# A change to a kernel

A Trainium2 kernel in raw Bass. Each change is traced through the code before it is run; then its result is given, and at the end why.

## The inputs

The reference program's inputs, by name, type and shape:

~~~text
x: float32 [8, 256, 256]
ctx_1024: float32 [8, 256, 256]
mask_1x1xSxS2_ik0: int32 [1, 1, 256, 256]
L0_xattn_Wq: float32 [256, 256]
L0_xattn_bq: float32 [256]
L0_xattn_Wk: float32 [256, 256]
L0_xattn_bk: float32 [256]
L0_xattn_Wv: float32 [256, 256]
L0_xattn_bv: float32 [256]
L0_xattn_Wo: float32 [256, 256]
L0_xattn_bo: float32 [256]
L0_ffn_gate_w: float32 [256, 8]
L0_ffn_w1: float32 [8, 256, 512]
L0_ffn_b1: float32 [8, 512]
L0_ffn_ln1_g: float32 [8, 512]
L0_ffn_ln1_b: float32 [8, 512]
L0_ffn_w2: float32 [8, 512, 256]
L0_ffn_b2: float32 [8, 256]
L0_ffn_ln_g: float32 [256]
L0_ffn_ln_b: float32 [256]
L1_xattn_Wq: float32 [256, 256]
L1_xattn_Wk: float32 [256, 256]
L1_xattn_Wv: float32 [256, 256]
L1_xattn_Wu: float32 [256, 256]
L1_xattn_bu: float32 [256]
L1_ffn_wg: float32 [32, 256]
L1_ffn_w1: float32 [32, 256, 256]
L1_ffn_w2: float32 [32, 256, 256]
L1_ffn_w3: float32 [32, 256, 256]
L1_ffn_sw1: float32 [256, 256]
L1_ffn_sw2: float32 [256, 256]
L1_ffn_sw3: float32 [256, 256]
~~~

## The kernel

This version passes the check below. Parts that the changes do not touch are left out, as marked.

~~~python
import numpy as np
import concourse.bass as bass
from concourse import mybir
from contextlib import ExitStack
fp32 = mybir.dt.float32
fp32r = mybir.dt.float32r
bf16 = mybir.dt.bfloat16
int32 = mybir.dt.int32
ALU = mybir.AluOpType
ACT = mybir.ActivationFunctionType
AX = mybir.AxisListType
P = 128
B, S, D = 8, 256, 256
N = B * S
NT = N // P
TB = S // P
KT = D // P
H, DH = 16, 16
HV = 32
# ... lines 20 to 26 stand in the diff
CHOOSE = 10
TILES0 = N * K0 // P + E0 - 1 + 1
E1, K1, H1 = 32, 4, 256
G1, LG1 = 8, 4
GE1 = E1 // G1
HT1 = H1 // P
CAP = int(1.25 * N * K1 / E1)
SLOTS1 = E1 * CAP
SLOT_TILES = [(s, min(P, CAP - s)) for s in range(0, CAP, P)]
class Program:
    def __init__(self, nc, dram):
        self.nc = nc
        self.dram = dram
        self.sems = {}
        self.stack = ExitStack()
        self.lasting = ExitStack()
        self.top = 16640
        self.limit = 229344
    def sem(self, name):
        if name not in self.sems:
            self.sems[name] = self.stack.enter_context(self.nc.semaphore(name))
        return self.sems[name]
    def pool_dma_sem(self, name):
        return self.lasting.enter_context(self.nc.semaphore(name))
    def renew_semaphores(self):
        sems = list(self.sems.values())
        def clear(engine, n):
            for sem in sems[n::5]:
                engine.sem_clear(sem)
        with self.nc.Block() as block:
            @block.sync
            def _(sp):
                clear(sp, 0)
            @block.tensor
            def _(pe):
                clear(pe, 1)
            @block.scalar
            def _(act):
                clear(act, 2)
            @block.vector
            def _(dve):
                clear(dve, 3)
            @block.gpsimd
            def _(pool):
                clear(pool, 4)
        self.stack.close()
        self.sems = {}
    def sb(self, name, shape, dtype):
        size = int(np.prod(shape[1:])) * (2 if dtype == bf16 else 4)
        at = self.top
        self.top = (at + size + 31) // 32 * 32
        assert self.top <= self.limit, (name, self.top)
        return self.nc.alloc_sbuf_tensor_at(name, shape, dtype, offset=at)
    def scratch(self, name, shape, dtype):
        return self.nc.dram_tensor(name, shape, dtype, kind="Internal").ap()
def across_partitions(ap, n):
    return bass.AP(ap.tensor, ap.offset, [[0, P], [1, n]])
def load_constants(p):
    nc, d = p.nc, p.dram
    c = {}
    c["x"] = p.sb("x_res", [P, NT, D], fp32)
    for l in (0, 1):
        for w in ("q", "k", "v", "o"):
            c[f"w{w}{l}"] = p.sb(f"w{w}{l}", [P, KT, D], fp32)
    for n in ("bq0", "bk0"):
        c[n] = p.sb(n, [P, KT], fp32)
    for n in ("bv0", "bo0", "bo1"):
        c[n] = p.sb(n, [P, D], fp32)
    c["ident"] = p.sb("ident", [P, P], fp32)
    c["identb"] = p.sb("identb", [P, P], bf16)
    c["mask_qk"] = p.sb("mask_qk", [P, TB, S], bf16)
    c["mask_kq"] = p.sb("mask_kq", [P, TB, S], bf16)
    c["minus_half"] = p.sb("minus_half", [P, NT], fp32)
    c["zero_row"] = p.sb("zero_row", [P, D], fp32)
    c["stats"] = p.sb("x_stats", [P, NT, 6], fp32)
    c["kv_loaded"], c["x_loaded"], made = p.sem("kv_weights_loaded"), p.sem("x_loaded"), p.sem("constants_made")
    ident_zero = p.sem("identity_zeroed")
    with nc.Block() as block:
        @block.sync
        def _(sp):
# ... lines 107 to 125 left out
class KeysAndValues:
# ... lines 127 to 149 left out
    def begin_dve(self, dve):
        for u in (0, 1):
            self.nc.vector.memset(self.vv[u][:, :, :, DH:DH + 1], 1.0).then_inc(self.ones, 1)
            self.nc.vector.memset(self.vv[u][:, :, :, DH + 1:HV], 0.0).then_inc(self.ones, 1)
# ... lines 154 to 193 left out
    def low(self, dve, b, u):
# ... lines 195 to 206 left out
        for t in range(TB):
            heads = self.ps_v[u][:, t].rearrange("p (h e) -> p h e", h=H)
            if self.l == 0:
                ins = nc.vector.tensor_tensor(self.vv[u][:, t, :, 0:DH], heads,
                                              c["bv0"][:].rearrange("p (h e) -> p h e", h=H), ALU.add)
            else:
                ins = nc.vector.tensor_copy(self.vv[u][:, t, :, 0:DH], heads)
# ... lines 214 to 313 left out
def first_projections(p, c):
# ... lines 315 to 321 left out
    with nc.Block() as block:
# ... lines 323 to 351 left out
        def _(dve):
            kv.begin_dve(dve)
            q.begin_dve(dve)
            dve.wait_ge(c["x_loaded"], 16)
            for t in range(NT):
                nc.vector.bn_stats(c["stats"][:, t], c["x"][:, t]).then_inc(x_stats, 1)
            dve.wait_ge(x_stats, NT)
            q.aggregate(dve, range(NT))
            dve.wait_ge(q_loaded, 32)
            nc.vector.tensor_scalar(c["wq0"][:], c["wq0"][:], DH ** -0.5, None, ALU.mult).then_inc(scaled, 1)
            nc.vector.tensor_scalar(c["bq0"][:], c["bq0"][:], DH ** -0.5, None, ALU.mult).then_inc(scaled, 1)
            dve.wait_ge(scaled, 2)
            dve.wait_ge(q.rstd_done, 1)
            in_steps(dve, B, [(0, on(dve, q.norm)), (0, on(dve, kv.low)), (2, on(dve, q.low))])
            dve.wait_ge(rest_loaded, 16 * 9)
            for n, m in enumerate(("mask_qk", "mask_kq")):
                nc.vector.tensor_scalar(c[m][:], raw[:, n], 0, NEG, ALU.is_equal, ALU.mult).then_inc(scaled, 1)
            nc.vector.tensor_scalar(c["wq1"][:], c["wq1"][:], D ** -0.5, None, ALU.mult).then_inc(scaled, 1)
            dve.wait_ge(scaled, 5)
    q.psum.close()
    kv.psum.close()
def attention(p, c, l, R, fill):
    nc = p.nc
    masked = l == 0
    start = p.top
    KS = [p.sb(f"k_stack{l}{u}", [STACK, H, S], fp32r) for u in (0, 1)]
    QS = [p.sb(f"q_stack{l}{u}", [STACK, H, S], fp32r) for u in (0, 1)]
    V = [p.sb(f"v{l}{u}", [P, TB, H, HV], fp32) for u in (0, 1)]
    NMAX = [p.sb(f"neg_max{l}{u}", [P, TB, H], fp32) for u in (0, 1)]
    MT = p.sb(f"neg_max_t{l}", [H, 2, S], fp32r)
    NP = 4
    PT = p.sb(f"probs{l}", [P, NP, TB, S], fp32)
    VT = p.sb(f"mixed_t{l}", [P, 2, S], fp32)
    RINV = p.sb(f"rinv{l}", [P, TB, H], fp32)
    O = p.sb(f"attn{l}", [P, TB, D], fp32)
    OT = p.sb(f"attn_t{l}", [P, KT, S], fp32)
    p.top = start
    psum = ExitStack()
    ps_s = [psum.enter_context(nc.psum_tensor(f"ps_s{l}{u}", [P, 2, S], fp32)) for u in (0, 1)]
    ps_p = [psum.enter_context(nc.psum_tensor(f"ps_p{l}{u}", [P, TB, S], fp32)) for u in (0, 1)]
    ps_v = psum.enter_context(nc.psum_tensor(f"ps_vt{l}", [P, 512], fp32))
    ps_o = psum.enter_context(nc.psum_tensor(f"ps_o{l}", [P, TB, 512], fp32))
    ps_m = psum.enter_context(nc.psum_tensor(f"ps_m{l}", [P, 512], fp32))
    ps_y = ps_o[:, 0].rearrange("p (t d) -> p t d", t=TB)
    md = p.scratch(f"md{l}", [B, 2, H, S], fp32)
    X = c["x"]
    first_set, stacks_set = p.sem(f"first_stacks_set{l}"), p.sem(f"stacks_set{l}")
    loaded = [[p.sem(f"kqv_loaded{l}{u}{part}") for part in (0, 1)] for u in (0, 1)]
    scored = p.sem(f"scored{l}")
    reduced = p.sem(f"max_reduced{l}")
    max_turned = p.sem(f"max_turned{l}")
    max_split = p.sem(f"max_split{l}")
    max_stored, max_loaded = p.sem(f"max_stored{l}"), p.sem(f"max_loaded{l}")
    shifted = p.sem(f"scores_shifted{l}")
    probs_done = p.sem(f"probs_done{l}")
    mixed = p.sem(f"values_mixed{l}")
    o_scaled, o_turned, ot_copied = p.sem(f"o_scaled{l}"), p.sem(f"o_turned{l}"), p.sem(f"ot_copied{l}")
    vt_copied, vt_turned = p.sem(f"vt_copied{l}"), p.sem(f"vt_turned{l}")
    y_done, x_added, bias_added = p.sem(f"y_done{l}"), p.sem(f"x_added{l}"), p.sem(f"bias_added{l}")
    LOADS = 7 * 16
    HH = H // 2
    G = H // HQ
    UNITS = (1, 1, 2, 1, 2, 1, 2, 2, 2, 2, 0, 0, 0, 0, 0, 0)
    assert sum(UNITS) == H and sum(UNITS[:6]) == HH
    TURN_MAXIMA = 10
    TURN_MIXED = {10: 0, 12: 1, 14: 2}
    TURN_LAST, NORMALISE, TURN_O, COPY_O, PROJECT, ADD = 1, 2, 5, 6, 7, 8
    R_TURN, R_COPY, R_LOGITS, R_EXP, R_NORM, R_COUNT, R_PLACE = 0, 1, 2, 4, 12, 14, 14
    R_CHOOSE = {6: (0,), 7: (1, 2), 8: (3, 4), 9: (5, 6), 10: (7, 8), 11: (9,)}
    def units(h):
        return range(sum(UNITS[:h]), sum(UNITS[:h + 1]))
    def exists(b, ahead):
        return not isinstance(b, int) or 0 <= b + ahead < B
    def each_batch(engine, f):
        f(0, 0)
        f(1, 1)
        with engine.Fori(0, B // 2 - 2) as i:
            f(i * 2 + 2, 0)
            f(i * 2 + 3, 1)
        f(B - 2, 0)
        f(B - 1, 1)
    with nc.Block() as block:
# ... lines 434 to 444 stand in the diff
                if exists(b, -2) and l == 1:
                    R.keep_turned(pool, b - 2)
                if exists(b, 0):
                    for t in range(TB):
                        at = X[:, bass.ds(b * TB + t, 1), :].rearrange("p o d -> p (o d)")
                        nc.gpsimd.tensor_tensor(at, at, c[f"bo{l}"][:], ALU.add).then_inc(bias_added, 1)
                if exists(b, -1):
                    R.invert(pool, b - 1)
                    if l == 0:
                        R.keep_xn(pool, b - 1, 1 - u)
                if exists(b, -2) and l == 1:
                    R.scatter(pool, b - 2, u)
            each_batch(pool, batch)
            batch(B, 0)
            if l == 1:
                R.keep_turned(pool, B - 1)
                pool.wait_ge(R.xt_kept, B + 1)
            else:
                pool.wait_ge(R.xn_kept, B + 2)
        @block.sync
        def _(sp):
            def load(b, u, part):
                sp.wait_ge(mixed, b * H + (part + 1) * HH)
                heads = slice(part * HH, (part + 1) * HH)
                for name, buf, parts in (("kd", KS[u], (0, 1, 0)), ("qd", QS[u], (0, 0, 1))):
                    for row, hl in enumerate(parts):
                        src = c[f"{name}{l}"][hl, :, bass.ds(b * S, S)].rearrange("(h e) t -> e h t", h=H)
                        sp.dma_start(buf[row * DH:(row + 1) * DH, heads].bitcast(fp32), src[:, heads])\
                            .then_inc(loaded[u][part], 16)
                sp.dma_start(V[u][:, :, heads],
                             c[f"vd{l}"][bass.ds(b * S, S), :].rearrange("(t p) (h e) -> p t h e", p=P, h=H)[:, :, heads])\
                    .then_inc(loaded[u][part], 16)
            def maxima(b, u):
                sp.wait_ge(max_split, b * 2 + 2)
                sp.dma_start(md[bass.ds(b, 1)].rearrange("o a h t -> h (o a) t"), MT[:].bitcast(fp32)).then_inc(max_stored, 16)
                sp.wait_ge(max_stored, b * 16 + 16)
# ... lines 481 to 487 stand in the diff
            load(1, 1, 0)
            maxima(0, 0)
            def batch(b, u):
                if exists(b, 1):
                    load(b + 1, 1 - u, 1)
                if exists(b, 2):
                    load(b + 2, u, 0)
                if exists(b, 1):
                    maxima(b + 1, 1 - u)
                if fill:
                    fill(sp, b)
            each_batch(sp, batch)
            if fill:
                sp.wait_ge(c["filled"], B * c["FILLS"] * 16)
        @block.tensor
        def _(pe):
            pe.sem_inc(mixed, 2 * H)
            pe.sem_inc(vt_turned, 2)
            def score(b, u, n):
                if n % HH == 0:
                    pe.wait_ge(loaded[u][n // HH], (use_of(b, u) + 1) * LOADS)
                pe.wait_ge(reduced, b * H + n + 1)
# ... lines 510 to 516 stand in the diff
                last.then_inc(scored, 1)
            def turn_maxima(b, u):
                pe.wait_ge(reduced, b * H + H + 2)
                for qt in range(TB):
                    last = nc.tensor.transpose(ps_m[0:H, qt * P:(qt + 1) * P], NMAX[u][:, qt], c["ident"][:])
                last.then_inc(max_turned, 1)
            def shift(b, u, h):
                pe.wait_ge(probs_done, b * H + h + 1)
                for kt in range(TB):
                    last = nc.tensor.matmul(ps_p[h % 2][:, kt], KS[u][:, h, kt * P:(kt + 1) * P], QS[u][:, h],
                                            start=True, stop=not masked)
                    if masked:
                        last = nc.tensor.matmul(ps_p[h % 2][:, kt], c["identb"][:], c["mask_kq"][:, kt],
                                                start=False, stop=True)
                last.then_inc(shifted, 1)
            def mix(b, u, h):
                pe.wait_ge(probs_done, b * H + h + 3)
                if h % HQ == 0:
                    pe.wait_ge(vt_copied, b * G + h // HQ + 1)
                rows = ps_v[h % HQ * HV:(h % HQ + 1) * HV, 0:S]
                for kt in range(TB):
                    last = nc.tensor.matmul(rows, V[u][:, kt, h], PT[:, h % NP, kt], start=kt == 0, stop=kt == TB - 1)
                last.then_inc(mixed, 1)
            def turn_mixed(b, g):
                pe.wait_ge(vt_copied, b * G + g + 2)
                if g == 0:
                    pe.wait_ge(o_scaled, b + 1)
                    pe.wait_ge(x_added, b + 1)
                for qt in range(TB):
                    last = nc.tensor.transpose(ps_o[:, qt, g * P:(g + 1) * P], VT[:, g % 2, qt * P:(qt + 1) * P], c["ident"][:])
                last.then_inc(vt_turned, 1)
            def turn_o(b):
                pe.wait_ge(o_scaled, b + 2)
                if isinstance(b, int) and b == 0:
                    pe.wait_ge(max_split, b * 2 + 4)
                for k in range(KT):
                    for t in range(TB):
                        last = nc.tensor.transpose(ps_m[:, k * S + t * P:k * S + (t + 1) * P], O[:, t, k * P:(k + 1) * P],
                                                   c["ident"][:])
                last.then_inc(o_turned, 1)
            def project(b):
                pe.wait_ge(ot_copied, b + 1)
                for t in range(TB):
                    for k in range(KT):
                        last = nc.tensor.matmul(ps_y[:, t], OT[:, k, t * P:(t + 1) * P], c[f"wo{l}"][:, k],
                                                start=k == 0, stop=k == KT - 1)
                last.then_inc(y_done, 1)
            R.begin_pe(pe)
            for n in range(H):
                score(0, 0, n)
            turn_maxima(0, 0)
            pe.wait_ge(stacks_set, 4)
            def batch(b, u):
                pe.wait_ge(max_loaded, b * 16 + 16)
                for h in range(H):
                    shift(b, u, h)
                    if exists(b, 1):
                        for n in units(h):
                            score(b + 1, 1 - u, n)
                    if h >= 1:
                        mix(b, u, h - 1)
                    elif exists(b, -1):
                        mix(b - 1, 1 - u, H - 1)
                    if exists(b, 1) and h == TURN_MAXIMA:
                        turn_maxima(b + 1, 1 - u)
                    if exists(b, -2):
                        if h == R_TURN:
                            R.turn(pe, b - 2, u, ps_m)
                        if h == R_LOGITS:
                            R.logits(pe, b - 2, ps_m)
                        if h == R_COUNT:
                            if exists(b, 1):
                                pe.wait_ge(max_split, b * 2 + 4)
                            R.count(pe, b - 2, ps_m)
                    if exists(b, -1):
                        if h == TURN_LAST:
                            turn_mixed(b - 1, G - 1)
                        if h == TURN_O:
                            if exists(b, -2):
                                pe.wait_ge(R.exp_done, b * TB)
                            turn_o(b - 1)
                        if h == PROJECT:
                            project(b - 1)
                    if h in TURN_MIXED:
                        turn_mixed(b, TURN_MIXED[h])
            each_batch(pe, batch)
            mix(B - 1, (B - 1) % 2, H - 1)
            turn_mixed(B - 1, G - 1)
            R.turn(pe, B - 2, 0, ps_m)
            R.logits(pe, B - 2, ps_m)
            pe.wait_ge(R.exp_done, B * TB)
            turn_o(B - 1)
            project(B - 1)
            R.count(pe, B - 2, ps_m)
            R.turn(pe, B - 1, 1, ps_m)
            R.logits(pe, B - 1, ps_m)
            pe.wait_ge(R.exp_done, (B + 1) * TB)
            R.count(pe, B - 1, ps_m)
        @block.vector
        def _(dve):
            dve.sem_inc(reduced, 2)
            dve.sem_inc(o_scaled, 1)
            dve.sem_inc(x_added, 1)
            def reduce(b, u, n):
                dve.wait_ge(scored, b * H + n + 1)
                hp = 2 * (n // 2)
                nc.vector.tensor_reduce(NMAX[u][:, n % 2, hp:hp + 2], ps_s[n % 2][:], AX.X, ALU.max,
                                        negate=True).then_inc(reduced, 1)
            def split_maxima(b):
                dve.wait_ge(max_turned, b + 1)
                if exists(b, -1):
                    dve.wait_ge(max_stored, b * 16)
                rows = ps_m[0:H, 0:S]
                nc.vector.tensor_copy(MT[:, 0], rows).then_inc(max_split, 1)
                dve.wait_ge(max_split, b * 2 + 1)
                nc.vector.tensor_tensor(MT[:, 1], rows, MT[:, 0].bitcast(fp32), ALU.subtract).then_inc(max_split, 1)
            sums = ps_o[:].rearrange("p t (h e) -> p t h e", h=H)
            def invert(b):
                dve.wait_ge(vt_turned, (b + 1) * G + 2)
                nc.vector.reciprocal(RINV[:], sums[:, :, :, DH]).then_inc(rinv_done, 1)
            def normalise(b, t):
                dve.wait_ge(rinv_done, b + 1)
                ins = nc.vector.tensor_tensor(O[:, t].rearrange("p (h e) -> p h e", h=H), sums[:, t, :, 0:DH],
                                              RINV[:, t].unsqueeze(2).broadcast_to([P, H, DH]), ALU.mult)
                if t == TB - 1:
                    ins.then_inc(o_scaled, 1)
            def add(b):
                dve.wait_ge(bias_added, b * TB + TB)
                dve.wait_ge(y_done, b + 1)
                at = X[:, bass.ds(b * TB, TB), :]
                nc.vector.tensor_tensor(at, ps_y[:], at, ALU.add).then_inc(x_added, 1)
            def stats(b, t):
                dve.wait_ge(x_added, b + 2)
                R.stats(dve, b, t)
            rinv_done = p.sem(f"rinv_done{l}")
            R.begin_dve(dve)
            nc.vector.memset(KS[0][32:64].bitcast(fp32), 0.0).then_inc(first_set, 1)
# ... lines 654 to 743 left out
    last = n // unroll
# ... lines 745 to 759 left out
    c["before"] = p.sb("before", [P, P], bf16)
# ... lines 761 to 786 left out
class Routing:
# ... lines 788 to 895 left out
    def turn(self, pe, r, u, bank):
        pe.wait_ge(self.xn_done, r + 2)
        pe.wait_ge(self.places_read, r + 1)
        for t in range(TB):
            for k in range(KT):
                last = self.nc.tensor.transpose(bank[:, k * S + t * P:k * S + (t + 1) * P], self.xn[u][:, t, k * P:(k + 1) * P],
                                                self.c["ident"][:])
        last.then_inc(self.xt_turned, 1)
    def copy_turned(self, act, r, bank):
# ... lines 905 to 908 left out
        self.nc.scalar.activation(self.xnt[:].rearrange("p k t -> p (k t)"), bank[:], ACT.Copy).then_inc(self.xt_copied, 1)
# ... lines 910 to 912 left out
    def logits(self, pe, r, bank):
        pe.wait_ge(self.xt_copied, r + 1)
        for t in range(TB):
            for k in range(KT):
                last = self.nc.tensor.matmul(bank[:, t * self.E:(t + 1) * self.E], self.xnt[:, k, t * P:(t + 1) * P],
                                             self.gate[:, k], start=k == 0, stop=k == KT - 1)
        last.then_inc(self.logits_done, 1)
    def top(self, dve, r, bank):
        dve.wait_ge(self.logits_done, r + 2)
        dve.wait_ge(self.exp_done, r * TB + TB)
        self.nc.vector.tensor_reduce(self.ntop[:], bank[:, 0:TB * self.E].rearrange("p (t e) -> p t e", t=TB), AX.X, ALU.max,
                                     negate=True).then_inc(self.top_done, 1)
    def exp(self, act, r, bank):
        act.wait_ge(self.top_done, r + 1)
        act.wait_ge(self.step, (r + 1) * self.STEPS)
        for t in range(TB):
            self.nc.scalar.activation(self.ex[:, t], bank[:, t * self.E:(t + 1) * self.E], ACT.Exp,
# ... lines 930 to 1021 left out
    def count(self, pe, r, bank):
        nc, E = self.nc, self.E
        pe.wait_ge(self.chosen, r + 1)
        nc.tensor.matmul(bank[:, 0:TB * E], self.c["before"][:], self.M[:].rearrange("p t e -> p (t e)"), start=True, stop=False)
        for t in range(TB - 1):
            nc.tensor.matmul(bank[:, (t + 1) * E:TB * E].rearrange("p (t e) -> p t e", e=E), self.c["ones"][:],
                             self.M[:, t:t + 1].broadcast_to([P, TB - 1 - t, E]), start=False, stop=t == TB - 2)
        for t in range(TB):
            last = nc.tensor.matmul(bank[:, TB * E:(TB + 1) * E], self.c["ones"][:], self.M[:, t], start=t == 0, stop=t == TB - 1)
        last.then_inc(self.counted, 1)
    def place(self, dve, r, u, bank):
# ... lines 1033 to 1037 left out
        then(nc.vector.tensor_tensor(self.where[:], bank[:, 0:TB * E].rearrange("p (t e) -> p t e", t=TB),
                                     self.carry[:].unsqueeze(1).broadcast_to([P, TB, E]), ALU.add))
        ready()
        nc.vector.tensor_tensor(self.carry[:], self.carry[:], bank[:, TB * E:(TB + 1) * E], ALU.add)\
# ... lines 1042 to 1741 left out
~~~

## The check

Each version is built for the chip and then run in the instruction-level simulator with its race detector on. The run must end, and the outputs must be finite and agree with the reference within bounds. A version can fail by a data race, a semaphore race, a deadlock, NaN or inf, wrong values, a read of memory that it has not written, or a refusal by the build. The simulator fills memory that was never written with NaN and refuses most reads of bytes that still belong to an earlier tile.

## Change 1, to the kernel above

~~~diff
--- before.py
+++ after.py
@@ -20,7 +20,8 @@
 HQ = P // HV
 NEG = -float(2 ** 100)
 EPS = 1e-5
-ROW_MAX = 64
+ROW_PAD = 64
+ROW_MAX = ROW_PAD + 1
 STACK = ROW_MAX + 2
 E0, K0, H0 = 8, 2, 512
 HT0 = H0 // P
@@ -434,11 +435,13 @@
         @block.gpsimd
         def _(pool):
             nc.gpsimd.memset(QS[0][32:64].bitcast(fp32), 0.0).then_inc(first_set, 1)
-            nc.gpsimd.memset(KS[0][ROW_MAX:STACK].bitcast(fp32), 1.0).then_inc(stacks_set, 1)
+            nc.gpsimd.memset(QS[0][ROW_PAD:STACK].bitcast(fp32), 0.0).then_inc(first_set, 1)
+            nc.gpsimd.memset(KS[0][ROW_PAD:STACK].bitcast(fp32), 1.0).then_inc(first_set, 1)
             nc.gpsimd.memset(QS[1][32:64].bitcast(fp32), 0.0).then_inc(stacks_set, 1)
+            nc.gpsimd.memset(QS[1][ROW_PAD:STACK].bitcast(fp32), 0.0).then_inc(stacks_set, 1)
             nc.gpsimd.memset(KS[1][32:64].bitcast(fp32), 0.0).then_inc(stacks_set, 1)
-            nc.gpsimd.memset(KS[1][ROW_MAX:STACK].bitcast(fp32), 1.0).then_inc(stacks_set, 1)
-            pool.wait_ge(first_set, 2)
+            nc.gpsimd.memset(KS[1][ROW_PAD:STACK].bitcast(fp32), 1.0).then_inc(stacks_set, 1)
+            pool.wait_ge(first_set, 4)
             pool.wait_ge(stacks_set, 4)
             R.begin_pool(pool)
             def batch(b, u):
@@ -481,7 +484,7 @@
                 sp.dma_start(QS[u][ROW_MAX:STACK].rearrange("a h t -> a (h t)").bitcast(fp32),
                              md[bass.ds(b, 1)].rearrange("o a h t -> (o a) (h t)")).then_inc(max_loaded, 16)
             sp.dma_start(R.gate[:], p.dram[f"m{l}_gate_w"]).then_inc(R.gate_loaded, 16)
-            sp.wait_ge(first_set, 2)
+            sp.wait_ge(first_set, 4)
             load(0, 0, 0)
             load(0, 0, 1)
             sp.wait_ge(stacks_set, 4)
@@ -510,7 +513,7 @@
                 bank, qt = ps_s[n % 2], n % 2
                 for j in (0, 1):
                     h = 2 * (n // 2) + j
-                    last = nc.tensor.matmul(bank[:, j], QS[u][0:3 * DH, h, qt * P:(qt + 1) * P], KS[u][0:3 * DH, h],
+                    last = nc.tensor.matmul(bank[:, j], QS[u][0:ROW_PAD + 1, h, qt * P:(qt + 1) * P], KS[u][0:ROW_PAD + 1, h],
                                             start=True, stop=not masked)
                     if masked:
                         last = nc.tensor.matmul(bank[:, j], c["identb"][:], c["mask_qk"][:, qt], start=False, stop=True)
~~~

### Trace

1. The hunks in order.
 - Constants: `ROW_PAD = 64` is new, `ROW_MAX` becomes 65 and `STACK` becomes 67. `KS` and `QS` gain a partition; their bytes per partition stay the same.
 - Pool prologue: there are seven memsets instead of four. `QS[0]` and `QS[1]` rows 64:67 are set to 0, and `KS[0]` and `KS[1]` rows 64:67 to 1. The `KS[0]` one moves from `stacks_set` to `first_set`, and the Pool wait rises from `first_set` 2 to 4.
 - SP: the maxima DMA, written with `ROW_MAX:STACK`, lands on rows 65:67. The wait on `first_set` becomes 4.
 - PE `score`: the operands become rows 0:65 instead of 0:48.

2. Row map. `load` writes rows 0:16, 16:32 and 32:48 with `parts` (0,1,0) for `KS` and (0,0,1) for `QS`. The memsets on 32:64 leave rows 48:64 at zero. Row 64 is 0 in `QS` and 1 in `KS`. Rows 65 and 66 are 1 in `KS` and carry the two maxima halves in `QS`. `md` has 2 in its second dimension and 67 - 65 = 2, so the DMA shapes agree.

3. Does `first_set` reach 4? DVE gives one with `nc.vector.memset(KS[0][32:64]...).then_inc(first_set, 1)`. Pool gives `QS[0][32:64]`, `QS[0][64:67]` and `KS[0][64:67]`. The total is 4. The old total was DVE plus one Pool increment, which agrees with the old wait for 2. The new wait needs every increment, so no subset of increments from two engines can satisfy it.

4. Does `stacks_set` reach 4? The increments are `QS[1][32:64]`, `QS[1][64:67]`, `KS[1][32:64]` and `KS[1][64:67]`, which make 4. The old four were `KS[0][64:66]`, `QS[1][32:64]`, `KS[1][32:64]` and `KS[1][64:66]`. One left and one came, so the unchanged waits in Pool, SP and PE still mean all of them. The DVE and ACT prologues are partly left out; any further wait on `first_set` there is not visible.

5. Deadlock in the prologue? The Pool memsets come before any Pool wait, and the visible DVE memset follows only `sem_inc` lines and `R.begin_dve(dve)`. SP waits for 4, loads, then waits for `stacks_set`. None of the seven memsets depends on SP or PE. There is no cycle.

6. Does `score(0, 0, 0)` read unwritten rows? It waits `loaded[0][0]` at `(use_of + 1) * LOADS`, which is 112 on the first use. Those seven DMAs are issued by SP after `sp.wait_ge(first_set, 4)`. So rows 32:64 and row 64 of both `KS[0]` and `QS[0]` are complete before the loads, and the full DMA count means that the loads have landed. This is the place where leaving `KS[0][64:67]` under `stacks_set` would have mattered, because PE waits for that semaphore only after scoring batch 0. The diff moves it.

7. The same for buffer 1. `load(1, 1, 0)` follows `sp.wait_ge(stacks_set, 4)` in SP order, and `score(1, 1, 0)` waits `loaded[1][0]`. The second half follows through `load(b + 1, 1 - u, 1)` in batch 0. Row 64 is ordered for both halves.

8. Does the wider `score` collide with the maxima DMA? `maxima(b + 1, 1 - u)` writes `QS[1-u]` at partitions 65 and 66. `score` reads partitions 0 to 64. With `ROW_MAX` at 64 the read of 0:65 would have touched the DMA's row, but at 65 the ranges are disjoint. That DMA also follows `turn_maxima`, which waits `reduced` at `b*H + H + 2`, after every score of the batch. Both facts keep it apart.

9. Do the zeroing memsets on `QS` rows 65:67 land on top of maxima? `maxima(0, 0)` is issued by SP after both set waits, so the `QS[0]` memset came first. `maxima(1, 1)` in batch 0 is after `stacks_set` as well. None of these memsets repeats within the block, so no later maxima are erased.

10. Middle trip, b = 4, u = 0: `load(6, 0, 0)` waits `mixed >= 6*16 + 8 = 104`. PE begins with `sem_inc(mixed, 32)`, so 72 mixes are done: batches 0 to 3 and heads 0 to 7 of batch 4. The PE scores of batch 4 were issued in batch 3, and matmuls complete in program order. The load overwrites heads 0:8 of rows 0:48 only, and the shifts of those heads came before their mixes. Row 64 is never rewritten, so the new read adds no reuse hazard. In the last trips, b = 6 and 7, `exists` drops the loads past B - 1 and row 64 keeps its value.

11. Values. In `score` the added products are rows 48:64, 0 times 0, and row 64, 0 times 1. All are finite because both sides are written. `shift` uses all 67 rows: row 64 adds 0 and rows 65 and 66 add the maxima halves times 1, as before. The max and the shifted score therefore stay consistent.

12. Legality. The memsets start at partition 64, a quadrant start, with 3 partitions, in SBUF, through a `bitcast(fp32)` view that the 32:64 memsets also use. The only access starting at 65 is a DMA, which selects its partitions through dim 0. `score` starts at partition 0 with contraction 65, within 128, and both operands have the same 65 rows. The output `bank[:, j]` is 256 fp32, 1 KiB, inside a bank. The mask matmul with contraction 128 joins the same group on the same output, and accumulation bits go by output and not by contraction rows.

13. PSUM and row tiles. The Trainium skill's PSUM page warns that TensorE writes from different row tiles into one bank can collide. A contraction of 65 starting at row 0 reaches into the third row group, and the accumulating mask matmul also starts at row 0. Neither sits in a separate row tile beside the other, so no such pair arises.

14. Space. The free-dim sizes of `KS` and `QS` are unchanged. `sb` sizes by `shape[1:]`, so `top` does not move. Partition 66 lies at the same offsets the allocation already reserves.

15. Weighing. Counts, row coverage and values all close. The riskiest new access is PE's first read of row 64 of `KS[0]`, before its wait on `stacks_set`. It is closed by the move to `first_set` with `sp.wait_ge(first_set, 4)` ahead of `load(0, 0, 0)`. The residue is an unseen use of `ROW_MAX` or `first_set` in omitted lines. The forecast is a pass.

Verdict before the run: it passes the check (chance of passing: 92 in 100).

### Result

The version passed the check. It also gave the right result on a Trainium2 chip.

## Why change 1 passed

A near version failed with a data race:

~~~text
RaceCondition: Single-core race (core 0)
READ(k_stack00_783) without proper synchronization with prior op WRITE(k_stack00_783) which is Pool instruction #19, but this READ is only synchronized with Pool instructions through #18.
Prior Instruction I-802 :  PL Memset out=[dt.float32@k_stack00_783_set+262144:[[4096, 3], [1, 4096]]] mode=Const constant=1065353216  update:S[stacks_set0]++1
[cut]
~~~

From that version to this one:

~~~diff
--- before.py
+++ after.py
@@ -437,11 +437,11 @@
             nc.gpsimd.memset(QS[0][32:64].bitcast(fp32), 0.0).then_inc(first_set, 1)
             nc.gpsimd.memset(QS[0][ROW_PAD:STACK].bitcast(fp32), 0.0).then_inc(first_set, 1)
-            nc.gpsimd.memset(KS[0][ROW_PAD:STACK].bitcast(fp32), 1.0).then_inc(stacks_set, 1)
+            nc.gpsimd.memset(KS[0][ROW_PAD:STACK].bitcast(fp32), 1.0).then_inc(first_set, 1)
             nc.gpsimd.memset(QS[1][32:64].bitcast(fp32), 0.0).then_inc(stacks_set, 1)
             nc.gpsimd.memset(QS[1][ROW_PAD:STACK].bitcast(fp32), 0.0).then_inc(stacks_set, 1)
             nc.gpsimd.memset(KS[1][32:64].bitcast(fp32), 0.0).then_inc(stacks_set, 1)
             nc.gpsimd.memset(KS[1][ROW_PAD:STACK].bitcast(fp32), 1.0).then_inc(stacks_set, 1)
-            pool.wait_ge(first_set, 3)
-            pool.wait_ge(stacks_set, 5)
+            pool.wait_ge(first_set, 4)
+            pool.wait_ge(stacks_set, 4)
             R.begin_pool(pool)
             def batch(b, u):
@@ -485,8 +485,8 @@
                              md[bass.ds(b, 1)].rearrange("o a h t -> (o a) (h t)")).then_inc(max_loaded, 16)
             sp.dma_start(R.gate[:], p.dram[f"m{l}_gate_w"]).then_inc(R.gate_loaded, 16)
-            sp.wait_ge(first_set, 3)
+            sp.wait_ge(first_set, 4)
             load(0, 0, 0)
             load(0, 0, 1)
-            sp.wait_ge(stacks_set, 5)
+            sp.wait_ge(stacks_set, 4)
             load(1, 1, 0)
             maxima(0, 0)
@@ -569,5 +569,5 @@
                 score(0, 0, n)
             turn_maxima(0, 0)
-            pe.wait_ge(stacks_set, 5)
+            pe.wait_ge(stacks_set, 4)
             def batch(b, u):
                 pe.wait_ge(max_loaded, b * 16 + 16)
~~~

The weak place is `score(0, 0, n)`. Its operands now end at `ROW_PAD + 1`, so batch 0 reads row 64 of `KS[0]` and `QS[0]`, where the old read stopped at row 48. PE reaches `pe.wait_ge(stacks_set, 4)` only after all scores of batch 0. Before them its visible waits are for `reduced`, which DVE raises and which orders no Pool memset, and for `loaded[0]`, whose DMAs SP issues after `sp.wait_ge(first_set, 4)`. By the code, then, `first_set` has to cover every writer of those rows.

This version does that: `KS[0][ROW_PAD:STACK]` increments `first_set`. The four increments are DVE's `KS[0][32:64]` and Pool's `QS[0][32:64]`, `QS[0][ROW_PAD:STACK]` and `KS[0][ROW_PAD:STACK]`.

The near version gave that `KS[0]` memset to `stacks_set` and waited for `first_set` 3. Its message names Pool instruction #19, I-802, a memset of 3 partitions of `k_stack00_783_set` at 262144 + `[4096, 3]` with `update:S[stacks_set0]++1`. The offset 262144 is 64 × 4096, row 64. The read was synchronised only through #18, likely the `QS[0]` row-64 memset. The reader is not named; it is likely a `score` matmul of batch 0.

The maxima DMA stays clear of the wider read because `ROW_MAX` is 65.

The trace in hindsight. Step 6 decided it and named the same ordering gap that the near version shows. Step 1 is false in "seven memsets instead of four": the old Pool prologue has five, two on `QS` and three on `KS`; step 4's count of `stacks_set` is right. The other numbers recount: `first_set` 4, `stacks_set` 4, LOADS 112, and 104 less the initial 32 giving 72 mixes. Steps 4 and 15 left open what the omitted lines do with `first_set` and `ROW_MAX`; the passing run shows that nothing there breaks the check.

To carry over. When a matmul's contraction range grows to rows that a setup memset fills, check that this memset is covered by a wait, directly or through the loads, or by a barrier, before the first matmul that reads them.
